# A change to a kernel

A Trainium2 kernel in raw Bass. Each change is traced through the code before it is run; then its result is given, and at the end why.

## The inputs

The reference program's inputs, by name, type and shape:

~~~text
L0_attn_x: float32 [16, 256, 128]
L0_attn_WQ_w: float32 [128, 128]
L0_attn_WQ_b: float32 [128]
L0_attn_WK_w: float32 [128, 128]
L0_attn_WK_b: float32 [128]
L0_attn_WV_w: float32 [128, 128]
L0_attn_WV_b: float32 [128]
L0_attn_Wo_w: float32 [128, 128]
L0_attn_Wo_b: float32 [128]
L0_ffn_router_w: float32 [8, 128]
L0_ffn_w_fc: float32 [8, 128, 512]
L0_ffn_b_fc: float32 [8, 512]
L0_ffn_w_proj: float32 [8, 512, 128]
L0_ffn_b_proj: float32 [8, 128]
L0_c: float32 [16, 128]
L0_wmod: float32 [128, 768]
~~~

## The kernel

This version passes the check below. Parts that the changes do not touch are left out, as marked.

~~~python
from contextlib import ExitStack
import numpy as np
import concourse.bass as bass
from concourse import mybir
F32 = mybir.dt.float32
F32R = mybir.dt.float32r
BF16 = mybir.dt.bfloat16
U32 = mybir.dt.uint32
I32 = mybir.dt.int32
ALU = mybir.AluOpType
ACT = mybir.ActivationFunctionType
AX = mybir.AxisListType.X
B, T, D = 16, 256, 128
HEADS, DK = 16, 8
P = 128
TILES = T // P
GROUPS = HEADS // 4
ROWS = 32
WAYS = ROWS // DK
UNITS = 3 * GROUPS
LAG = 7
EXPERTS, HID = 8, 512
# ... lines 23 to 30 left out
GROUP_TILES = [n * TILES for n in GROUP_B]
GROUP_FROM = [0, GROUP_TILES[0]]
# ... lines 33 to 35 left out
RING = 6
# ... lines 37 to 47 left out
class Step:
    def __init__(self, t, i=None, u=0):
        self.t, self.i, self.u = t, i, u
    def has(self, d):
        return 0 <= self.t + d < B
# ... lines 53 to 57 left out
    def wait(self, eng, sem, d, per, n):
        if self.t + d >= 0:
            eng.wait_ge(sem, self.value(d, per, n))
# ... lines 61 to 69 left out
    def pick(self, ap, axis, d):
        b = self.t + d
        if self.i is None:
            index = [slice(None)] * len(ap.shape)
            index[axis] = b
            return ap[tuple(index)]
        names = [f"x{n}" for n in range(len(ap.shape))]
        left = " ".join("(tt uu)" if n == axis else x for n, x in enumerate(names))
        right = " ".join("tt uu" if n == axis else x for n, x in enumerate(names))
        v = ap.rearrange(f"{left} -> {right}", uu=2)
        index = [slice(None)] * len(v.shape)
        index[axis] = bass.ds(self.i + b // 2, 1)
        index[axis + 1] = b % 2
        v = v[tuple(index)]
        names = [f"y{n}" for n in range(len(v.shape))]
        new = names[:axis] + [f"(y{axis} y{axis + 1})"] + names[axis + 2:]
        return v.rearrange(f"{' '.join(names)} -> {' '.join(new)}")
def steps(eng, emit):
# ... lines 88 to 90 left out
        for u in range(2):
            emit(Step(FIRST + u, i, u))
# ... lines 93 to 111 stand in the diff
assert PLACE + 2 < LONE * RING
SORT_PARTS = (0, 4, 6, 12, 16, 18, 24, 28, 30, 36, 38, 40, 40, 40, 40, 40)
assert SORT_PARTS[-1] == 2 * GROUP_TILES[0]
# ... lines 115 to 118 left out
def exp_unit(n):
    return ((n - LAG) % UNITS, -1 if n < LAG else 0)
# ... lines 121 to 133 stand in the diff
                return x, d - back
    return None
def block_program(nc, x, c_t, wmod, wqkv, bqkv, wo, bo, router, w_fc, b_fc, w_proj, b_proj,
                  cos, sin, ident, causal, route, places, blank, out):
    with ExitStack() as ctx:
        def sb(name, shape, dt=F32):
            return ctx.enter_context(nc.sbuf_tensor(name, shape, dt))
        def psum(name):
            return ctx.enter_context(nc.psum_tensor(name, [P, 512], F32))
        def sem(name):
            return ctx.enter_context(nc.semaphore(name))
        def parted(name, shapes):
            sizes = [int(np.prod(shape)) for shape in shapes]
            whole = sb(name, [P, sum(sizes)])
            parts, at = [], 0
            for shape, size in zip(shapes, sizes):
                dims = [f"x{n}" for n in range(len(shape))]
                kw = {d: v for d, v in zip(dims[1:], shape[1:])}
                parts.append(whole[:, at:at + size].rearrange(f"p ({' '.join(dims)}) -> p {' '.join(dims)}", **kw))
                at += size
            return whole, parts
        turned_a = sb("turned_a", [P, 2 * T])
# ... lines 156 to 158 left out
        wqk_s = sb("wqk_s", [P, 4, P])
# ... lines 160 to 162 left out
        ident_s = sb("ident_s", [P, P])
# ... lines 164 to 166 left out
        wqkv_s = sb("wqkv_s", [P, 384])
# ... lines 168 to 178 left out
        c_exp = sb("c_exp", [P, B])
        c_den = sb("c_den", [P, B])
# ... lines 181 to 189 stand in the diff
        x_in = [sb(f"x_in{n}", [P, TILES, D]) for n in range(2)]
        stats = sb("stats", [P, TILES, 6])
# ... lines 192 to 198 stand in the diff
        v_wide = [v_wides[:, n] for n in range(2)]
        with nc.sbuf_tensor("k_diags", [P, 2, GROUPS, 4, T], F32R) as k_diags:
# ... lines 201 to 209 left out
        maxima = sb("maxima", [P, TILES, HEADS])
        shifts = sb("shifts", [P, 2, TILES, P], F32R)
        shift_t = [sb(f"shift_t{n}", [8, T], F32R) for n in range(2)]
        probs = sb("probs", [P, 2, UNITS // GROUPS, 512])
# ... lines 214 to 218 left out
        x1 = sb("x1", [P, B, TILES, D])
# ... lines 220 to 250 left out
        def over_of(t, size):
# ... lines 252 to 257 stand in the diff
        cuts = [0]
# ... lines 259 to 266 left out
        row_in = [row_in_all[:, n] for n in range(RING)]
# ... lines 268 to 271 left out
        row_t = [x_in[0][:, n, :] for n in range(2)]
        y_bias = [x_in[1][:, 0, :], x_in[1][:, 1, :], x_res[0][:, 0, :]]
        y_pair = [t[:, n * 4 * T:(n + 1) * 4 * T].rearrange("p (b a k d) -> p b a k d", b=PAIR, a=TILES, k=2)
                  for t in (after_q, over_of(probs, 8 * T)) for n in range(2)]
# ... lines 276 to 286 stand in the diff
        names = """loaded_a loaded_b loaded_c loaded_o loaded_w gate_out gate_in zeroed ones_in
        masks_ready c_exp_done c_den_done c_sig_done silu_done mod_mm gate_mm mod_done sign_done neg_done size_done gate_done
        permuted tables_tr tables_done
        causal_done stats_done moments_done eps_done rstd_done z_done zt_done ht_done
        qk_mm rot_mm v_mm qk_turned rot_turned roped_done high_done low_done k_stacked stacked k_spread v_done
        max_mm max_done shift_high shifts_done shift_tr shift_out shift_in score_mm exp_done pv_mm heads_done
        heads_tr rsum_done attn_done attn_tr attn_t_done wo_mm wo_bias wo_gated x1_done x1_kept dve_passed pool_passed
# ... lines 294 to 296 left out
        staged_done x_turned row_t_done up_mm gelu_done down_mm y_done
        y_summed y_gated final_done written sp_passed tails_done""".split()
        S = {n: sem(n) for n in names}
# ... lines 300 to 331 left out
        def _(sp):
# ... lines 333 to 335 left out
            sp.dma_start(ident_s[:], ident).then_inc(S["loaded_b"], 16)
# ... lines 337 to 341 left out
            def emit(s):
                if s.has(3):
                    s.hold(sp, S["z_done"], 1, 2, 2, S["sp_passed"])
                    sp.dma_start(x_in[(s.t + 1) % 2][:], s.pick(x_v, 0, 3)).then_inc(x_loaded[(s.t + 1) % 2], 16)
# ... lines 346 to 349 left out
                if s.t == -1:
# ... lines 351 to 353 left out
                    sp.dma_start(gate_dram, gate_row[:]).then_inc(S["gate_out"], 16)
                if s.has(-1):
                    s.hold(sp, S["x1_done"], -3, 1, 1, S["sp_passed"])
                    sp.dma_start(x_res[(s.t - 1) % 2][:], s.pick(x_v, 0, -1)).then_inc(xres_loaded[(s.t - 1) % 2], 16)
# ... lines 358 to 376 left out
                def spread_k():
                    if s.has(1):
# ... lines 379 to 381 left out
                        for w in range(4):
                            at = slice(ROWS * w, ROWS * (w + 1))
                            sp.dma_start(k_diag[(s.t + 1) % 2][at, :, w, :].bitcast(F32), k_stack[at].bitcast(F32)).then_inc(S["k_spread"], 16)
# ... lines 385 to 419 left out
            def store(n):
                sp.wait_ge(S["final_done"], PAIR * (n + 1))
                sp.dma_start(out_v[:, PAIR * n:PAIR * (n + 1)].rearrange("p b a d -> p (b a) d"),
                             x1[:, PAIR * n:PAIR * (n + 1)].rearrange("p b a d -> p (b a) d")).then_inc(S["written"], 16)
            sp.wait_ge(S["sorted_a"], 16 * 2 * GROUP_TILES[0])
            sp.wait_ge(S["score_mm"], UNITS * B)
# ... lines 426 to 450 left out
        def _(pool):
# ... lines 452 to 479 left out
            def emit(s):
# ... lines 481 to 496 left out
                def keep_causal(g, m, d):
                    if s.has(d):
                        s.hold(pool, S["exp_done"], d, UNITS, 3 * g + 2 + m, S["pool_passed"])
# ... lines 500 to 503 left out
                        nc.gpsimd.affine_select(four, four, [[0, 4], [1, P]], ALU.is_ge, 0.0, base=0,
                                                channel_multiplier=-1).then_inc(S["causal_done"], 1)
                def rope_sum():
                    if s.has(1):
                        s.hold(pool, S["rot_turned"], 1, 2, 2, S["pool_passed"])
                        s.hold(pool, S["low_done"], 0, 1, 1, S["pool_passed"])
                        nc.gpsimd.tensor_tensor(roped[:], turned_a[:], turned_b[:], ALU.add).then_inc(S["roped_done"], 1)
                wide = [P, TILES, D]
                for n in range(UNITS):
                    if n in SELECT_AT:
# ... lines 514 to 520 stand in the diff
                            for m in range(RESIDUAL_AT - TILES_AT):
                                send(*round_of(m))
                        s.hold(pool, S["moments2_done"], -2, 2, 2, S["pool_passed"])
                        nc.gpsimd.tensor_scalar_add(var_eps2[:], moments2[:, :, 1], EPS).then_inc(S["eps2_done"], 1)
                        s.wait(pool, S["eps2_done"], -2, 1, 1)
# ... lines 526 to 532 stand in the diff
                        gate = gate_now[s.t % 2]
                        s.hold(pool, S["z2_done"], -2, 2, 2, S["pool_passed"])
                        nc.gpsimd.tensor_tensor(row_scaled[:], z2[:], gate[:, 2 * D:3 * D].rearrange("p (o d) -> p o d", o=1).broadcast_to(wide),
                                                ALU.mult).then_inc(S["row_scaled"], 1)
                        s.hold(pool, S["row_scaled"], -2, 1, 1, S["pool_passed"])
# ... lines 538 to 544 stand in the diff
                        s.wait(pool, S["z_done"], 1, 2, 2)
                        nc.gpsimd.tensor_tensor(rstd[:], var_eps[:], half_s[:], ALU.pow).then_inc(S["rstd_done"], 1)
            steps(pool, emit)
            rest = NORMALISE_AT - TILES_AT
# ... lines 549 to 566 left out
            def final(b):
                pool.wait_ge(S["y_gated"], b + 1)
                nc.gpsimd.tensor_tensor(x1[:, b], y_gated[b % 2], x1[:, b], ALU.add).then_inc(S["final_done"], 1)
# ... lines 570 to 579 left out
        def _(act_e):
            act_e.wait_ge(S["loaded_a"], 32)
            nc.scalar.activation(c_exp[:], c_s[:], ACT.Exp, scale=-1.0).then_inc(S["c_exp_done"], 1)
            def gelu(i, u):
                act_e.wait_ge(S["up_mm"], i * RING + (u + 1))
                for hc in range(HC):
                    if hc == HC - 1:
                        nc.scalar.activation(y_bias[u % 3], staged[u % 3][:, HID + HC:], ACT.Copy, scale=row_in[u][:, D:D + 1])
                    nc.scalar.activation(act[u % 2][:, hc, :], ps_sc[u % 2][:, hc * P:(hc + 1) * P], ACT.Gelu_apprx_tanh,
# ... lines 589 to 595 stand in the diff
                    turned_out(i, u + 2)
            def gap_exponential(group):
                js = slice(GROUP_FROM[group], GROUP_FROM[group] + GROUP_TILES[group])
                act_e.wait_ge(S["gap_done"], group + 1)
                nc.scalar.activation(gap_exp[:, js], gap[:, js], ACT.Exp).then_inc(S["gap_exp_done"], 1)
            def emit(s):
                def high_part():
                    s.wait(act_e, S["roped_done"], 1, 1, 1)
                    s.wait(act_e, S["stacked"], 0, STACKED, STACKED)
                    s.wait(act_e, S["k_stacked"], 0, 48, 48)
                    nc.scalar.activation(high[:].rearrange("p c t -> p (c t)"), roped[:], ACT.Copy).then_inc(S["high_done"], 1)
                def exp(u, d):
                    g, c = divmod(u, 3)
                    s.wait(act_e, S["score_mm"], d, UNITS, u + 1)
                    if c == 0 and g >= 2:
                        s.wait(act_e, S["pv_mm"], d, 4, g - 1)
                    elif c == 0:
                        s.wait(act_e, S["pv_mm"], d - 1, 4, g + 3)
                    nc.scalar.activation(probs[:, g % 2, c], ps_sc[u % 2][:], ACT.Exp, scale=SCALE).then_inc(S["exp_done"], 1)
                def heads_out(g, d):
                    s.wait(act_e, S["pv_mm"], d, 4, g + 1)
                    s.wait(act_e, S["heads_tr"], d - 1, 2, 2)
                    nc.scalar.activation(heads_t[:, g, :], ps_pv[:, 0:T], ACT.Copy).then_inc(S["heads_done"], 1)
                def shift_out(g, d):
                    s.wait(act_e, S["shift_tr"], d, 4, g + 1)
                    if g >= 2:
                        s.wait(act_e, S["shift_in"], d, 4 * SHIFTED, SHIFTED * (g - 1))
                    else:
                        s.wait(act_e, S["shift_in"], d - 1, 4 * SHIFTED, SHIFTED * (g + 3))
                    nc.scalar.activation(shift_t[g % 2][:], misc[BANK[f"sh{g}"]][0:8, 0:T], ACT.Copy).then_inc(S["shift_out"], 1)
                    s.wait(act_e, S["shift_out"], d, 4, g + 1)
                    act_e.dma_start(shift_rows_of(q_stack[(s.t + d) % 2])[:, g, :], shift_t[g % 2][:].bitcast(F32)).then_inc(S["shift_in"], 16)
                def take_out(name, d):
                    bank = misc[BANK[name]]
                    if name[:2] == "sh":
                        shift_out(int(name[2]), d)
                    elif name == "attnT":
                        s.wait(act_e, S["attn_tr"], -2, 1, 1)
# ... lines 634 to 645 stand in the diff
                        s.wait(act_e, S["router_mm"], -3, 1, 1)
                        m = s.pick(mod[:], 1, -2)
                        nc.scalar.activation(h2_now[:], bank[:, 0:T], ACT.Identity,
                                             bias=m[:, 2:3], scale=m[:, 3:4]).then_inc(S["h2_done"], 1)
                for n in range(UNITS):
                    if s.t == B + 1 and n >= TILES_AT:
                        if n == TILES_AT:
                            act_e.wait_ge(S["z_done"], 2 * B)
                            for u in range(2):
                                turned_out(0, u)
                        gelu_and_turned(*round_of(n - TILES_AT))
                    u, d = exp_unit(n)
                    if s.has(d):
# ... lines 659 to 668 stand in the diff
            steps(act_e, emit)
            for n in range(TILES_IN, LONE * RING):
# ... lines 671 to 673 left out
            with act_e.Fori(LONE, ROUNDS - 1) as i:
# ... lines 675 to 679 left out
        def _(dve):
            dve.wait_ge(S["loaded_b"], 96)
            nc.vector.tensor_copy(mask_b[:], causal_s[:, 0, :]).then_inc(S["masks_ready"], 1)
            nc.vector.tensor_copy(ident_b[:], ident_s[:]).then_inc(S["masks_ready"], 1)
# ... lines 684 to 688 left out
            def permute_halves(dst, src):
                to = dst.rearrange("p (w f i g) -> p f w i g", w=4, f=2, i=DK // 2)
                of = src.rearrange("p (g w f i) -> p f w i g", g=GROUPS, w=4, f=2)
                for f in range(2):
                    nc.vector.tensor_copy(to[:, f], of[:, 1 - f]).then_inc(S["permuted"], 1)
            bias_p = turned_a[:].rearrange("p (n c) -> p n c", n=4)
            table_p = turned_b[:].rearrange("p (n c) -> p n c", n=4)
            for n in range(2):
                for dst, src in ((wqk_s, wqkv_s), (bias_p, bqkv_s)):
# ... lines 698 to 706 left out
            nc.vector.tensor_tensor(c_silu[:], c_s[:], c_sig[:], ALU.mult).then_inc(S["silu_done"], 1)
            dve.wait_ge(S["mod_mm"], 1)
            for n in range(4):
                nc.vector.tensor_scalar_add(mod[:, :, n], ps_max[0][:, n * B:(n + 1) * B],
# ... lines 711 to 725 stand in the diff
            nc.vector.tensor_copy(rope_t[:].rearrange("p n t -> p (n t)"), ps_sc[1][:]).then_inc(S["tables_done"], 1)
            def statistics(s, d, src, st, mo, sd, md):
# ... lines 728 to 732 left out
            def normalise(s, d, src, mo, rs, zz, rd, zd, readers):
# ... lines 734 to 737 left out
                for a in range(TILES):
                    nc.vector.tensor_scalar(zz[:, a, :], src[:, a, :], mo[:, a, 0:1], rs[:, a:a + 1],
                                            ALU.subtract, ALU.mult).then_inc(S[zd], 1)
# ... lines 741 to 746 left out
            def weighted(i, u):
                dve.wait_ge(S["down_mm"], i * RING + (u + 1))
                nc.vector.scalar_tensor_tensor(out=y_out[u], in0=ps_y[u % 2][:, 0:D], scalar=row_in[u][:, D:D + 1],
                                               in1=y_bias[u % 3], op0=ALU.mult, op1=ALU.add).then_inc(S["y_done"], 1)
            def final(b):
# ... lines 752 to 762 left out
                nc.vector.tensor_tensor(y_gated[b % 2], y_sum[b % 2], gate, ALU.mult).then_inc(S["y_gated"], 1)
# ... lines 764 to 769 left out
            def first_tile():
                dve.wait_ge(S["score_mm"], UNITS * B)
# ... lines 772 to 782 left out
            def choose(group):
# ... lines 784 to 793 left out
                to = slice(js.start + group, js.stop + group)
                nc.vector.tensor_tensor(chosen[:, to], hot[:, 0, js], hot[:, 1, js], ALU.add).then_inc(S["chosen_done"], 1)
            def read_ranks(group, bank):
                dve.wait_ge(S["rank_mm"], group + 1)
                n = (GROUP_TILES[group] + 1) * EXPERTS
                to = slice(GROUP_FROM[group] + group, GROUP_FROM[group] + group + GROUP_TILES[group] + 1)
                nc.vector.tensor_copy(ranks[:, to].rearrange("p n e -> p (n e)"), bank[:, RANKS_AT:RANKS_AT + n]
                                      ).then_inc(S["ranks_read"], 1)
            def first_tiles(group):
# ... lines 803 to 818 left out
                nc.vector.tensor_tensor(share[:, 1, js], first, gap_exp[:, js],
                                        ALU.mult).then_inc(S["shared"], 1)
                dve.wait_ge(S["route_step"], done + 3)
                sq = [P, EXPERTS, EXPERTS]
                nc.vector.tensor_tensor(ahead[:], before_r.rearrange("p (e f) -> p e f", f=EXPERTS),
                                        tiles_of[:].rearrange("p (o f) -> p o f", o=1).broadcast_to(sq),
                                        ALU.mult).then_inc(S["route_step"], 1)
# ... lines 826 to 830 left out
            def place(group):
# ... lines 832 to 840 left out
                for k in range(2):
                    nc.vector.tensor_tensor(slot_hot[:, k, js], slot_all[:, js], hot[:, k, js], ALU.mult).then_inc(S["route_step"], 1)
# ... lines 843 to 847 left out
            def experts_of_tiles(group):
# ... lines 849 to 851 left out
                nc.vector.tensor_tensor(reached[:, 0:ROW_TILES[group]], tile_r[:, ts].rearrange("p (n o) -> p n o", o=1).broadcast_to(wide),
                                        base[0:1].rearrange("p (o e) -> p o e", o=1).broadcast_to(wide),
                                        ALU.is_ge).then_inc(S["route_step"], 1)
# ... lines 855 to 858 left out
            def emit(s):
                def turn_with(name, dst, at, sem_name):
                    bank = misc[BANK[name]]
                    s.wait(dve, S[f"{name}_mm"], 1, 1, 1)
                    s.wait(dve, S["roped_done"], 0, 1, 1)
                    if s.t == -1:
                        dve.wait_ge(S["tables_done"], 2)
                    for n in range(2):
                        nc.vector.scalar_tensor_tensor(
                            out=dst[:, n * T:(n + 1) * T], in0=bank[:, n * T:(n + 1) * T], scalar=bias_t[:, at + n:at + n + 1],
                            in1=rope_t[:, at // 2, :], op0=ALU.add, op1=ALU.mult).then_inc(S[sem_name], 1)
# ... lines 870 to 882 left out
                def divide(a):
# ... lines 884 to 888 left out
                    nc.vector.tensor_tensor(attn[:, a], m[:, :, 0:DK],
                                            rsum[:, a, :].rearrange("p (h o) -> p h o", o=1).broadcast_to([P, HEADS, DK]),
                                            ALU.mult).then_inc(S["attn_done"], 1)
                def residual():
# ... lines 893 to 897 left out
                    nc.vector.tensor_tensor(proj_b[:], misc[BANK["wo"]][:, 0:T].rearrange("p (a d) -> p a d", a=TILES),
# ... lines 899 to 901 left out
                    nc.vector.tensor_tensor(proj_g[:], proj_b[:], gate, ALU.mult).then_inc(S["wo_gated"], 1)
# ... lines 903 to 907 left out
                def maxima_of(m):
# ... lines 909 to 918 stand in the diff
                    if g >= 2:
# ... lines 920 to 924 left out
                    m = maxima[:, :, 4 * g:4 * g + 4]
                    v = shifts[:, g % 2, :, 0:8].rearrange("p a (w f) -> p a w f", f=2)
                    nc.vector.tensor_scalar(v[:, :, :, 0], m, -1.0, None, ALU.mult).then_inc(S["shift_high"], 1)
                    s.wait(dve, S["shift_high"], 0, 4, g + 1)
                    nc.vector.scalar_tensor_tensor(out=v[:, :, :, 1], in0=m, scalar=-1.0, in1=v[:, :, :, 0].bitcast(F32),
                                                   op0=ALU.mult, op1=ALU.subtract).then_inc(S["shifts_done"], 1)
                for n in range(UNITS):
                    if s.t == B + 1 and n >= TILES_AT:
                        if n == TILES_AT:
                            first_tile()
                        tile(*round_of(n - TILES_AT))
                    if s.has(0):
# ... lines 937 to 954 stand in the diff
                        if n == 0:
# ... lines 956 to 960 left out
                    if n == LOGITS_AT and s.has(-2):
                        s.wait(dve, S["router_mm"], -2, 1, 1)
                        if s.t == LAST:
                            read_ranks(0, misc[BANK["router"]])
                            first_tiles(0)
                            place(0)
                            experts_of_tiles(0)
# ... lines 968 to 976 stand in the diff
                        divide(1)
# ... lines 978 to 981 left out
            for n in range(TILES_IN, LONE * RING):
# ... lines 983 to 987 left out
                elif n == RANK:
                    read_ranks(1, misc[BANK["router"]])
# ... lines 990 to 1007 left out
        def _(pe):
            def take(name, s):
# ... lines 1010 to 1014 left out
                return misc[BANK[name]]
            def rank(group, bank):
                pe.wait_ge(S["chosen_done"], group + 1)
                nt = GROUP_TILES[group]
                at = GROUP_FROM[group] + group
                nc.tensor.matmul(bank[:, RANKS_AT:RANKS_AT + (nt + 1) * EXPERTS], strict[:],
                                 chosen[:, at:at + nt + 1].rearrange("p n e -> p (n e)"),
                                 start=True, stop=False, skip_group_check=True)
                for n in range(nt):
                    later = nt - n
                    last = nc.tensor.matmul(
                        bank[:, RANKS_AT + (n + 1) * EXPERTS:RANKS_AT + (nt + 1) * EXPERTS].rearrange("p (n e) -> p n e", e=EXPERTS),
                        ones[:], chosen[:, at + n:at + n + 1, :].broadcast_to([P, later, EXPERTS]),
                        start=False, stop=(n == nt - 1), skip_group_check=True)
                last.then_inc(S["rank_mm"], 1)
# ... lines 1030 to 1036 stand in the diff
                for hc in range(HC):
                    last = nc.tensor.matmul(ps_sc[u % 2][:, hc * P:(hc + 1) * P], staged[u % 3][:, hc * P:(hc + 1) * P],
                                            row_t[u % 2], start=True, stop=True)
                last.then_inc(S["up_mm"], 1)
            def down(i, u):
                pe.wait_ge(S["gelu_done"], i * (RING * HC) + (u + 1) * HC)
                for hc in range(HC):
                    last = nc.tensor.matmul(ps_y[u % 2][:, 0:D], act[u % 2][:, hc, :],
                                            staged_proj[u % 3][:, hc, :],
                                            start=(hc == 0), stop=(hc == HC - 1))
                last.then_inc(S["down_mm"], 1)
# ... lines 1048 to 1056 left out
            def first_tile():
                pe.wait_ge(S["loaded_c"], 64)
                pe.wait_ge(S["max_done"], B * UNITS)
# ... lines 1060 to 1065 stand in the diff
            pe.wait_ge(S["silu_done"], 1)
            for n, j in enumerate((0, 1, 3, 4)):
                last = nc.tensor.matmul(ps_max[0][:, n * B:(n + 1) * B], wmod_s[:, j * D:(j + 1) * D], c_silu[:],
                                        start=True, stop=True)
            last.then_inc(S["mod_mm"], 1)
            for n, j in enumerate((2, 5, 4, 3)):
                last = nc.tensor.matmul(ps_max[1][0:B, n * D:(n + 1) * D], c_silu[:], wmod_s[:, j * D:(j + 1) * D],
                                        start=True, stop=True)
            last.then_inc(S["gate_mm"], 1)
            pe.wait_ge(S["masks_ready"], 4)
            pe.wait_ge(S["permuted"], 16)
            for bank, table in ((ps_sc[0], turned_a), (ps_sc[1], turned_b)):
                for n in range(4):
                    last = nc.tensor.transpose(bank[:, n * P:(n + 1) * P], table[:, n * P:(n + 1) * P], ident_s[:])
                last.then_inc(S["tables_tr"], 1)
# ... lines 1081 to 1090 stand in the diff
                        pe.wait_ge(S["gate_done"], 3)
                        pe.wait_ge(S["zeroed"], 10)
                    if m == 0:
# ... lines 1094 to 1100 stand in the diff
                        nc.tensor.matmul(bank[:].rearrange("p (w k) -> p w k", w=4), ident_b[:],
                                         mask_b[:].rearrange("p (o k) -> p o k", o=1).broadcast_to([P, 4, P]),
                                         start=False, stop=True, skip_group_check=True).then_inc(S["max_mm"], 1)
                    else:
                        w = 2 * (c - 1)
                        nc.tensor.matmul(bank[:], q[:, g, P:T], ks[:, g, w:w + 2, :].rearrange("p w k -> p (w k)"),
                                         start=True, stop=False, skip_group_check=True)
                        nc.tensor.matmul(bank[:].rearrange("p (w k) -> p w k", w=2)[:, :, P:T], ident_b[:],
                                         mask_b[:].rearrange("p (o k) -> p o k", o=1).broadcast_to([P, 2, P]),
                                         start=False, stop=True, skip_group_check=True).then_inc(S["max_mm"], 1)
                def scores(u, d):
# ... lines 1112 to 1114 left out
                    if u >= 2:
                        s.wait(pe, S["exp_done"], d, UNITS, u - 1)
                    else:
                        s.wait(pe, S["exp_done"], d - 1, UNITS, UNITS + u - 1)
# ... lines 1119 to 1122 left out
                    if c < 2:
                        for n in range(2):
                            last = nc.tensor.matmul(bank[:, n * T:(n + 1) * T], ks[:, g, 2 * c + n, 0:P], q[:, g, :],
                                                    start=True, stop=True)
                    else:
                        for w in range(4):
                            last = nc.tensor.matmul(bank[:, w * P:(w + 1) * P], ks[:, g, w, P:T], q[:, g, P:T],
                                                    start=True, stop=True)
                    last.then_inc(S["score_mm"], 1)
                def shift_turned(g, d):
                    s.wait(pe, S["shifts_done"], d, 4, g + 1)
                    bank = take(f"sh{g}", s)
                    for a in range(TILES):
                        last = nc.tensor.transpose(bank[:, a * P:(a + 1) * P], shifts[:, g % 2, a, :].bitcast(F32), ident_s[:])
                    last.then_inc(S["shift_tr"], 1)
                def weigh(g, d):
# ... lines 1139 to 1148 left out
                    for a in range(TILES):
                        for w in range(4):
                            last = nc.tensor.matmul(
# ... lines 1152 to 1154 left out
                    last.then_inc(S["pv_mm"], 1)
                def fill(name, d):
                    if name[:2] == "sh":
                        shift_turned(int(name[2]), d)
                    elif name[:5] == "heads":
# ... lines 1160 to 1162 left out
                        for g in range(GROUPS):
                            last = nc.tensor.transpose(bank[:, g * P:(g + 1) * P],
                                                       heads_t[:, g, a * P:(a + 1) * P], ident_s[:])
                        last.then_inc(S["heads_tr"], 1)
                    elif name == "attnT":
                        s.wait(pe, S["attn_done"], -2, 2, 2)
                        bank = take(name, s)
                        for a in range(TILES):
                            last = nc.tensor.transpose(bank[:, a * P:(a + 1) * P],
# ... lines 1172 to 1178 stand in the diff
                        last.then_inc(S["zt_done"], 1)
                    elif name == "wo":
                        s.wait(pe, S["attn_t_done"], -2, 1, 1)
# ... lines 1182 to 1184 left out
                        for a in range(TILES):
                            last = nc.tensor.matmul(bank[:, a * D:(a + 1) * D], attn_t[:, a * P:(a + 1) * P], wo_s[:],
                                                    start=True, stop=True)
                        last.then_inc(S["wo_mm"], 1)
                    elif name in ("qk", "rot"):
                        s.wait(pe, S["ht_done"], 1, 1, 1)
# ... lines 1191 to 1202 stand in the diff
                        s.wait(pe, S["z2_done"], -2, 2, 2)
                        bank = take(name, s)
                        for a in range(TILES):
                            last = nc.tensor.transpose(bank[:, a * P:(a + 1) * P], z2[:, a, :], ident_s[:])
                        last.then_inc(S["z2_tr"], 1)
                    elif name == "router":
                        s.wait(pe, S["h2_done"], -2, 1, 1)
                        bank = take(name, s)
                        for a in range(TILES):
                            last = nc.tensor.matmul(bank[:, a * EXPERTS:(a + 1) * EXPERTS], h2_now[:, a * P:(a + 1) * P],
                                                    router_s[:], start=True, stop=True)
                        last.then_inc(S["router_mm"], 1)
                        if s.t == LAST:
                            rank(0, bank)
                for n in range(UNITS):
                    if s.t == B + 1 and n >= TILES_AT:
                        if n == TILES_AT:
                            first_tile()
                        tile(*round_of(n - TILES_AT))
# ... lines 1222 to 1234 stand in the diff
                if n == RANK:
                    rank(1, misc[BANK["router"]])
# ... lines 1237 to 1253 left out
    after = np.triu(np.full((P, P), MASKED, np.float32), 1)
# ... lines 1255 to 1286 left out
~~~

## The check

Each version is built for the chip and then run in the instruction-level simulator with its race detector on. The run must end, and the outputs must be finite and agree with the reference within bounds. A version can fail by a data race, a semaphore race, a deadlock, NaN or inf, wrong values, a read of memory that it has not written, or a refusal by the build. The simulator fills memory that was never written with NaN and refuses most reads of bytes that still belong to an earlier tile. The race detector takes semaphore waits and drains, with what follows from them, as order. Queue order serves between TensorE's matmuls and transposes, except in the row-tile case below; on another engine it does not order a compute instruction's write after an earlier compute instruction's read, whatever the distance. It also counts as data races, when nothing orders them, two engines on one PSUM bank and 32-partition quadrant, reads included; two matmuls from different row tiles of one tiling mode into one bank and quadrant; and two Pool instructions in which different Q7 cores both read or both write the same 16 partitions, the cores being counted from each operand's start partition. A wait on an engine's compute instruction covers its earlier compute instructions. Most reads of SBUF or PSUM bytes last written under another tensor's name are refused, padding included.

## Change 1, to the kernel above

~~~diff
--- before.py
+++ after.py
@@ -93,19 +93,21 @@
     for t in range(LAST, B + 2):
         emit(Step(t))
 USES = {
-    0: [('zT', 1), ('attnT', -2)],
-    1: [('sh3', -1), ('qk', 1)],
-    2: [('rot', 1)],
-    3: [('wo', -2)],
-    4: [('sh0', 0)],
-    7: [('sh1', 0), ('z2T', -2)],
-    9: [('router', -2), ('v', 1)],
-    10: [('sh2', 0), ('heads0', -1), ('heads1', -1)],
+    0: [('sh3', -1), ('qk', 1)],
+    1: [('rot', 1), ('attnT', -2)],
+    3: [('sh0', 0), ('wo', -2)],
+    5: [('zT', 2)],
+    6: [('sh1', 0)],
+    7: [('z2T', -2)],
+    9: [('sh2', 0), ('router', -2), ('v', 1)],
+    10: [('heads0', -1)],
+    11: [('heads1', -1)],
 }
 MISC = [use for slot in sorted(USES) for use in USES[slot]]
-assert len(MISC) % 2 == 0
-RESIDUAL_AT, NORMALISE_AT, LOGITS_AT = 4, 6, 9
-TILES_AT = 1
+BANK = {'sh3': 0, 'qk': 1, 'rot': 2, 'attnT': 0, 'sh0': 0, 'wo': 1, 'zT': 2, 'sh1': 0, 'z2T': 1,
+        'sh2': 1, 'router': 2, 'v': 0, 'heads0': 1, 'heads1': 2}
+RESIDUAL_AT, NORMALISE_AT, LOGITS_AT = 4, 6, 10
+TILES_AT = 2
 TILES_IN = UNITS - TILES_AT
 LONE = 4
 SEARCH, MARK, RANK, PLACE = (TILES_IN + n for n in range(4))
@@ -121,13 +123,11 @@
 STACKED = 16 * 4
 SPREAD = 16 * 4
 SHIFTED = 16
-BANK = {name: n % 2 for n, (name, _) in enumerate(MISC)}
 def before(name, s):
     at = [n for n, (x, _) in enumerate(MISC) if x == name][0]
-    bank = at % 2
     for back in range(0, 3):
         for n in range(len(MISC) - 1, -1, -1):
-            if n % 2 != bank or (back == 0 and n >= at):
+            if BANK[MISC[n][0]] != BANK[name] or (back == 0 and n >= at):
                 continue
             x, d = MISC[n]
             if 0 <= s.t - back + d < B:
@@ -181,9 +181,6 @@
         c_sig = sb("c_sig", [P, B])
         c_silu = sb("c_silu", [P, B])
         mod = sb("mod", [P, B, 4])
-        gate_sign = sb("gate_sign", [B, 2 * D])
-        gate_neg = sb("gate_neg", [B, 2 * D])
-        gate_size = sb("gate_size", [B, 2 * D])
         gate_row = sb("gate_row", [B, 4 * D])
         gate_now = [sb(f"gate_now{n}", [P, 4 * D]) for n in range(2)]
         gates = sb("gates", [P, B, D])
@@ -192,7 +189,7 @@
         moments = sb("moments", [P, TILES, 2])
         var_eps = sb("var_eps", [P, TILES])
         rstd = sb("rstd", [P, TILES])
-        h_t = sb("h_t", [P, T])
+        h_t = [sb(f"h_t{n}", [P, T]) for n in range(2)]
         high = sb("high", [P, 2, T], F32R)
         low = sb("low", [P, 2, T], F32R)
         v_wides = sb("v_wides", [P, 2, TILES, HEADS, ROWS])
@@ -252,6 +249,7 @@
             flat = t[:].rearrange("p " + " ".join(f"x{n}" for n in range(len(t.shape) - 1)) + " -> p ("
                                   + " ".join(f"x{n}" for n in range(len(t.shape) - 1)) + ")")
             return flat[:, 0:size]
+        gate_sign, gate_neg, gate_size = [over_of(x1, 6 * D)[0:B, n * 2 * D:(n + 1) * 2 * D] for n in range(3)]
         wmod_s = over_of(heads_t, 6 * D)
         cos_s, sin_s = [over_of(probs, 1024)[:, n * 512:(n + 1) * 512].rearrange("p (a c) -> p a c", a=TILES) for n in range(2)]
         free = after_k
@@ -276,11 +274,12 @@
         sums = next_free(4 * T).rearrange("p (n a d) -> p n a d", n=4, a=TILES)
         y_sum = [sums[:, n] for n in range(2)]
         y_gated = [sums[:, 2 + n] for n in range(2)]
-        misc = [psum(f"misc{n}") for n in range(2)]
-        ps_max = [psum(f"ps_max{n}") for n in range(3)]
+        misc = [psum(f"misc{n}") for n in range(3)]
+        ps_max = [psum(f"ps_max{n}") for n in range(2)]
         ps_sc = [psum(f"ps_sc{n}") for n in range(2)]
         ps_pv = psum("ps_pv")
         ps_y = [ps_pv, ps_max[1]]
+        ps_turn = [ps_max[0], misc[0]]
         gate_dram = nc.dram_tensor("gate_rows", [B, 4 * D], F32).ap()
         sorted_dram = nc.dram_tensor("sorted_rows", [ALL_ROW_TILES * P, ROW], F32).ap()
         result_dram = nc.dram_tensor("results", [B * T * 2, D], F32).ap()
@@ -514,7 +513,7 @@
                         keep_causal(*SELECT_AT[n])
                     if n in (0, 5, 9):
                         sort_some((0, 5, 9).index(n))
-                    if n == 4:
+                    if n == 3:
                         rope_sum()
                     if n == RESIDUAL_AT + 1 and s.has(-2):
                         if s.t == B + 1:
@@ -526,7 +525,7 @@
                         s.wait(pool, S["z2_done"], -3, 2, 2)
                         nc.gpsimd.tensor_tensor(rstd2[:], var_eps2[:], half_s[:], ALU.pow).then_inc(S["rstd2_done"], 1)
                         nc.gpsimd.tensor_copy(s.pick(x1[:], 1, -2), x1_now[:]).then_inc(S["x1_kept"], 1)
-                    if n == NORMALISE_AT + 2 and s.has(-2):
+                    if n == NORMALISE_AT + 1 and s.has(-2):
                         if s.t == B + 1:
                             for m in range(RESIDUAL_AT - TILES_AT, NORMALISE_AT - TILES_AT):
                                 send(*round_of(m))
@@ -538,7 +537,7 @@
                         nc.gpsimd.tensor_tensor(s.pick(rows_v, 1, -2)[:, :, 0:D], row_scaled[:],
                                                 gate[:, 3 * D:4 * D].rearrange("p (o d) -> p o d", o=1).broadcast_to(wide),
                                                 ALU.add).then_inc(S["rows_done"], 1)
-                    if n == 9 and s.has(2):
+                    if n == 2 and s.has(2):
                         s.hold(pool, S["moments_done"], 2, 2, 2, S["pool_passed"])
                         nc.gpsimd.tensor_scalar_add(var_eps[:], moments[:, :, 1], EPS).then_inc(S["eps_done"], 1)
                         s.wait(pool, S["eps_done"], 2, 1, 1)
@@ -589,7 +588,7 @@
                                          bias=staged[u % 3][:, HID + hc:HID + hc + 1]).then_inc(S["gelu_done"], 1)
             def turned_out(i, u):
                 act_e.wait_ge(S["x_turned"], i * RING + (u + 1))
-                nc.scalar.activation(row_t[u % 2], ps_max[2 * (u % 2)][:, 0:P], ACT.Copy).then_inc(S["row_t_done"], 1)
+                nc.scalar.activation(row_t[u % 2], ps_turn[u % 2][:, 0:P], ACT.Copy).then_inc(S["row_t_done"], 1)
             def gelu_and_turned(i, u):
                 gelu(i, u)
                 if not (isinstance(i, int) and i * RING + u + 2 >= ALL_ROW_TILES):
@@ -634,12 +633,12 @@
                         s.wait(act_e, S["wo_mm"], -3, 1, 1)
                         nc.scalar.activation(attn_t[:], bank[:, 0:T], ACT.Copy).then_inc(S["attn_t_done"], 1)
                     elif name == "zT":
-                        s.wait(act_e, S["zt_done"], 1, 1, 1)
+                        s.wait(act_e, S["zt_done"], 2, 1, 1)
                         s.wait(act_e, S["v_mm"], 0, 1, 1)
-                        if s.t == -1:
+                        if s.t == -2:
                             act_e.wait_ge(S["mod_done"], 4)
-                        m = s.pick(mod[:], 1, 1)
-                        nc.scalar.activation(h_t[:], bank[:, 0:T], ACT.Identity,
+                        m = s.pick(mod[:], 1, 2)
+                        nc.scalar.activation(h_t[s.t % 2][:], bank[:, 0:T], ACT.Identity,
                                              bias=m[:, 0:1], scale=m[:, 1:2]).then_inc(S["ht_done"], 1)
                     elif name == "z2T":
                         s.wait(act_e, S["z2_tr"], -2, 1, 1)
@@ -659,10 +658,10 @@
                         exp(u, d)
                     if n in HEADS_OUT_AT and s.has(HEADS_OUT_AT[n][1]):
                         heads_out(*HEADS_OUT_AT[n])
-                    for name, d in USES.get(n, []):
+                    for name, d in USES.get(n - 1, []):
                         if s.has(d):
                             take_out(name, d)
-                    if n == 5 and s.has(1):
+                    if n == 4 and s.has(1):
                         high_part()
                     if s.t == LAST and n == 8:
                         gap_exponential(0)
@@ -711,15 +710,15 @@
                                             float(n % 2)).then_inc(S["mod_done"], 1)
             dve.wait_ge(S["gate_mm"], 1)
             g = ps_max[1][0:B, 0:2 * D]
-            nc.vector.tensor_scalar(gate_sign[:], g, 0.0, 2.0, ALU.is_ge, ALU.mult).then_inc(S["sign_done"], 1)
-            nc.vector.tensor_scalar(gate_neg[:], g, -1.0, 0.25, ALU.mult, ALU.max).then_inc(S["neg_done"], 1)
+            nc.vector.tensor_scalar(gate_sign, g, 0.0, 2.0, ALU.is_ge, ALU.mult).then_inc(S["sign_done"], 1)
+            nc.vector.tensor_scalar(gate_neg, g, -1.0, 0.25, ALU.mult, ALU.max).then_inc(S["neg_done"], 1)
             dve.wait_ge(S["neg_done"], 1)
-            nc.vector.tensor_tensor(gate_size[:], g, gate_neg[:], ALU.max).then_inc(S["size_done"], 1)
+            nc.vector.tensor_tensor(gate_size, g, gate_neg, ALU.max).then_inc(S["size_done"], 1)
             dve.wait_ge(S["sign_done"], 1)
             dve.wait_ge(S["size_done"], 1)
             nc.vector.tensor_scalar_add(gate_row[:, 2 * D:3 * D], ps_max[1][0:B, 2 * D:3 * D], 1.0).then_inc(S["gate_done"], 1)
             nc.vector.tensor_copy(gate_row[:, 3 * D:4 * D], ps_max[1][0:B, 3 * D:4 * D]).then_inc(S["gate_done"], 1)
-            nc.vector.scalar_tensor_tensor(out=gate_row[:, 0:2 * D], in0=gate_sign[:], scalar=-1.0, in1=gate_size[:],
+            nc.vector.scalar_tensor_tensor(out=gate_row[:, 0:2 * D], in0=gate_sign, scalar=-1.0, in1=gate_size,
                                            op0=ALU.add, op1=ALU.mult).then_inc(S["gate_done"], 1)
             dve.wait_ge(S["tables_tr"], 2)
             nc.vector.tensor_copy(bias_t[:], ps_sc[0][:].rearrange("p (n c) -> p n c", n=4)[:, :, 0]).then_inc(S["tables_done"], 1)
@@ -909,10 +908,10 @@
                     g, c = divmod(m, 3)
                     s.hold(dve, S["max_mm"], 0, UNITS, m + 1, S["dve_passed"])
                     if c == 0:
-                        to, of = maxima[:, 0, 4 * g:4 * g + 4], ps_max[m % 3][:].rearrange("p (w k) -> p w k", w=4)
+                        to, of = maxima[:, 0, 4 * g:4 * g + 4], ps_max[m % 2][:].rearrange("p (w k) -> p w k", w=4)
                     else:
                         at = 4 * g + 2 * (c - 1)
-                        to, of = maxima[:, 1, at:at + 2], ps_max[m % 3][:].rearrange("p (w k) -> p w k", w=2)
+                        to, of = maxima[:, 1, at:at + 2], ps_max[m % 2][:].rearrange("p (w k) -> p w k", w=2)
                     nc.vector.tensor_reduce(to, of, AX, ALU.max).then_inc(S["max_done"], 1)
                 def shift(g):
                     s.wait(dve, S["max_done"], 0, UNITS, 3 * g + 3)
@@ -937,18 +936,18 @@
                         maxima_of(n)
                         if n in SHIFT_AT:
                             shift(SHIFT_AT[n])
+                    if n == 1 and s.has(1):
+                        turn_with("qk", turned_a, 0, "qk_turned")
                     if n == 2 and s.has(1):
-                        turn_with("qk", turned_a, 0, "qk_turned")
-                    if n == 3 and s.has(1):
                         turn_with("rot", turned_b, 2, "rot_turned")
                     if n == RESIDUAL_AT and s.has(-2):
                         residual()
                         statistics(s, -2, x1_now, stats2, moments2, "stats2_done", "moments2_done")
-                    if n == 6 and s.has(1):
+                    if n == 5 and s.has(1):
                         low_part()
                     if n == NORMALISE_AT and s.has(-2):
                         normalise(s, -2, x1_now, moments2, rstd2, z2, "rstd2_done", "z2_done", "z2_tr")
-                    if n == 8 and s.has(2):
+                    if n == 1 and s.has(2):
                         s.slot_wait(dve, x_loaded, 2)
                         statistics(s, 2, x_in[s.t % 2], stats, moments, "stats_done", "moments_done")
                     if s.t == LAST and 4 * n < GROUP_TILES[0]:
@@ -968,9 +967,9 @@
                             dve.wait_ge(S["ranks_read"], 1)
                         nc.vector.tensor_copy(s.pick(logits[:], 1, -2),
                                               misc[BANK["router"]][:, 0:TILES * EXPERTS]).then_inc(S["logits_done"], 1)
-                    if n == 9 and s.has(1):
+                    if n == 10 and s.has(1):
                         values()
-                    if n == 10 and s.has(2):
+                    if n == 3 and s.has(2):
                         normalise(s, 2, x_in[s.t % 2], moments, rstd, z, "rstd_done", "z_done", "zt_done")
                     if n == UNITS - 1 and s.has(-1):
                         divide(0)
@@ -1030,7 +1029,7 @@
             def turn(i, u):
                 n = u // RING + 1
                 pe.wait_ge(row_loaded[u % RING], i * 16 + 16 * n)
-                nc.tensor.transpose(ps_max[2 * (u % 2)][:, 0:P], row_in[u % RING][:, 0:D], ident_s[:]).then_inc(S["x_turned"], 1)
+                nc.tensor.transpose(ps_turn[u % 2][:, 0:P], row_in[u % RING][:, 0:D], ident_s[:]).then_inc(S["x_turned"], 1)
             def up(i, u):
                 pe.wait_ge(S["row_t_done"], i * RING + (u + 1))
                 pe.wait_ge(S["staged_done"], i * RING + (u + 1))
@@ -1060,6 +1059,7 @@
                 pe.wait_ge(S["exp_done"], B * UNITS)
                 pe.wait_ge(S["heads_done"], B * 4)
                 pe.wait_ge(S["shift_out"], B * 4)
+                pe.wait_ge(S["attn_t_done"], B)
                 turn(0, 0)
                 turn(0, 1)
                 up(0, 0)
@@ -1081,10 +1081,10 @@
             def emit(s):
                 def scores_for_max(m):
                     g, c = divmod(m, 3)
-                    if m >= 3:
-                        s.wait(pe, S["max_done"], 0, UNITS, m - 2)
+                    if m >= 2:
+                        s.wait(pe, S["max_done"], 0, UNITS, m - 1)
                     else:
-                        s.wait(pe, S["max_done"], -1, UNITS, UNITS + m - 2)
+                        s.wait(pe, S["max_done"], -1, UNITS, UNITS + m - 1)
                     if s.t == 0 and m == 0:
                         pe.wait_ge(S["mod_done"], 4)
                         pe.wait_ge(S["size_done"], 1)
@@ -1094,7 +1094,7 @@
                         s.wait(pe, S["stacked"], 0, STACKED, STACKED)
                         s.wait(pe, S["k_spread"], 0, SPREAD, SPREAD)
                     q, ks = q_stack[s.t % 2], k_diag[s.t % 2]
-                    bank = ps_max[m % 3]
+                    bank = ps_max[m % 2]
                     if c == 0:
                         nc.tensor.matmul(bank[:].rearrange("p (w k) -> p w k", w=4), q[:, g, 0:P], ks[:, g, :, 0:P],
                                          start=True, stop=False, skip_group_check=True)
@@ -1172,7 +1172,7 @@
                                                        attn[:, a].rearrange("p h d -> p (h d)"), ident_s[:])
                         last.then_inc(S["attn_tr"], 1)
                     elif name == "zT":
-                        s.wait(pe, S["z_done"], 1, 2, 2)
+                        s.wait(pe, S["z_done"], 2, 2, 2)
                         bank = take(name, s)
                         for a in range(TILES):
                             last = nc.tensor.transpose(bank[:, a * P:(a + 1) * P], z[:, a, :], ident_s[:])
@@ -1191,12 +1191,12 @@
                         bank = take(name, s)
                         at = 0 if name == "qk" else 2
                         for n in range(2):
-                            last = nc.tensor.matmul(bank[:, n * T:(n + 1) * T], wqk_s[:, at + n, :], h_t[:], start=True, stop=True)
+                            last = nc.tensor.matmul(bank[:, n * T:(n + 1) * T], wqk_s[:, at + n, :], h_t[(s.t + 1) % 2][:], start=True, stop=True)
                         last.then_inc(S[f"{name}_mm"], 1)
                     elif name == "v":
                         bank = take(name, s)
                         for a in range(TILES):
-                            last = nc.tensor.matmul(bank[:, a * D:(a + 1) * D], h_t[:, a * P:(a + 1) * P], wqkv_s[:, 2 * D:3 * D],
+                            last = nc.tensor.matmul(bank[:, a * D:(a + 1) * D], h_t[(s.t + 1) % 2][:, a * P:(a + 1) * P], wqkv_s[:, 2 * D:3 * D],
                                                     start=True, stop=True)
                         last.then_inc(S["v_mm"], 1)
                     elif name == "z2T":
@@ -1222,13 +1222,13 @@
                     u, d = exp_unit(n)
                     if s.has(d):
                         scores(u, d)
+                    if s.has(0):
+                        scores_for_max(n)
                     if n in PV_AT and s.has(PV_AT[n][1]):
                         weigh(*PV_AT[n])
                     for name, d in USES.get(n, []):
                         if s.has(d):
                             fill(name, d)
-                    if s.has(0):
-                        scores_for_max(n)
             steps(pe, emit)
             for n in range(TILES_IN, LONE * RING):
                 tile(*round_of(n))
~~~

### Trace

1. The diff in order.
 - USES: new slots and offsets. zT moves to slot 5 with d=2, attnT to slot 1, wo to 3, heads1 to 11.
 - An explicit BANK map over three misc banks. LOGITS_AT goes 9→10 and TILES_AT 1→2.
 - before(): compares BANK values.
 - gate_sign, gate_neg and gate_size: own tensors become views of x1.
 - h_t: two buffers.
 - PSUM: misc 2→3 banks, ps_max 3→2, new ps_turn = [ps_max[0], misc[0]].
 - Pool: rope_sum n=3, row scaling NORMALISE_AT+1, var_eps at n=2.
 - ScalarE: turned_out reads ps_turn, zT uses d=2, take_out uses slot n-1, high_part n=4.
 - VectorE: gate views, ps_max[m % 2], qk at n=1, low_part n=5, stats n=1, values n=10, normalise n=3.
 - TensorE: turn into ps_turn, first_tile gains a wait on attn_t_done, max waits m-1, h_t slots, scores_for_max before weigh and the fills.

2. PSUM totals: 3 misc + 2 ps_max + 2 ps_sc + 1 ps_pv = 8 banks of 2 KiB, the size the Trainium skill's PSUM page gives. SBUF: h_t adds 1 KiB per partition, while the three gate tensors of 256 fp32 each free 3 KiB, so it shrinks.

3. Gate views: are x1 bytes claimed by anyone else at setup? `over_of(x1, 6 * D)` covers columns 0..767, that is batches 0 to 2. VectorE writes and reads them under the name x1 before `gate_done`. The first later write is Pool's `tensor_copy(s.pick(x1[:], 1, -2), ...)` at t=2, behind `moments2_done`, an increment by a later VectorE instruction. That closes it.

4. h_t: ScalarE writes batch t+2 into `h_t[s.t % 2]`, and the readers qk, rot and v use `h_t[(s.t + 1) % 2]` for batch t+1. At t=5 batch 7 goes into slot 1, last read for batch 5. `s.wait(act_e, S["v_mm"], 0, 1, 1)` waits for batch 5's v, and v is issued after qk and rot. The Trainium skill's tensor page says matmuls complete in program order. At t=-2 the mod_done wait has moved along with the first use. Sound.

5. ps_max with two banks: m=2 reuses bank 0 and waits max_done for m-1 = 1, which is maxima_of(0). m=0 waits 11 of the previous batch, whose m=10 was the last in bank 0. m=1 waits 12, covering m=11. Counts agree.

6. Statistics at n=1: could moments be overwritten while the earlier normalise still reads them? In the same n=1, `turn_with("qk", ...)` precedes it and waits qk_mm of batch t+1, which follows ht_done, zt_done and z_done of that batch. So batch t+1's normalise is complete. Pool's var_eps at n=2 waits moments_done, and VectorE's normalise at n=3 takes its rstd. No cycle there.

7. The misc banks in a middle step:
 - bank 0: sh3 (0), attnT (1), sh0 (3), sh1 (6), v (9)
 - bank 1: qk (0), wo (3), z2T (7), sh2 (9), heads0 (10)
 - bank 2: rot (1), zT (5), router (9), heads1 (11)

 ScalarE takes out at slot + 1, and VectorE reads qk at 1, rot at 2, wo at 4, router and v at 10, heads at 11. Each evacuation comes before the next fill of its bank needs it. heads1 at slot 11 would be taken out at n=12, outside the loop, but heads are drained by VectorE's divide. The waits inside take() are on lines left out; the printed before() finds the right predecessor.

8. Moving scores_for_max ahead of the fills: at n it needs only maxima_of(n-2), and VectorE's maxima_of(n) then no longer stands behind the fills of slot n. This loosens the middle steps.

9. The tail at t = B+1 = 17, n = TILES_AT = 2. Does ps_turn[1] = misc[0] have a free bank? Its last user is attnT of batch 15, filled by TensorE at n=1 (17-2=15). TensorE's first_tile now holds `pe.wait_ge(S["attn_t_done"], B)` ahead of `turn(0, 0)`, so it needs 16.

10. Who makes the sixteenth attn_t_done? It rises by one per batch, in ScalarE's `take_out` for attnT: `nc.scalar.activation(attn_t[:], bank[:, 0:T], ACT.Copy).then_inc(S["attn_t_done"], 1)`. attnT sits in slot 1, and the ScalarE loop is now `for name, d in USES.get(n - 1, [])`, so at t=17 it runs at n=2. Before n=2 the count is 15.

11. What stands ahead of it in ScalarE's own queue at n=2? The loop body opens with
`if s.t == B + 1 and n >= TILES_AT:` / `if n == TILES_AT:` / `act_e.wait_ge(S["z_done"], 2 * B)` / `turned_out(0, u)` for u = 0, 1, then `gelu_and_turned(*round_of(n - TILES_AT))`. The take_out loop comes later in the same body. `turned_out(0, 0)` starts with `act_e.wait_ge(S["x_turned"], i * RING + (u + 1))`, which is x_turned ≥ 1.

12. Who increments x_turned? The only printed producer is `turn`, a TensorE transpose ending `.then_inc(S["x_turned"], 1)`. The first is turn(0, 0), in first_tile, after the attn_t_done wait. TensorE calls first_tile at n=2 of t=17. Could an earlier turn have run? first_tile is the start of the tile rounds, and its arguments are (0, 0) and (0, 1). x_turned is 0.

13. The cycle is closed: ScalarE waits x_turned ≥ 1 before it issues the attnT copy, and TensorE waits attn_t_done ≥ 16 before it issues the transpose that raises x_turned. Both waits sit on in-order instruction streams, and no other engine increments either semaphore in the printed lines. In the old order attnT was filled and taken out at slot 0, before TILES_AT = 1; the n-1 shift makes its take-out coincide with TILES_AT.

14. Remaining: rank(0) writes misc[2] after router, and VectorE's read_ranks precedes the logits copy, so heads1 waits for both. rank(1) also uses misc[2], idle by then. No fault found there.

15. Weighing: steps 2 to 8 and 14 give no failure before t=17. Steps 9 to 13 give a circular wait that holds on every schedule at n=2 of the last step. The forecast is a hang: TensorE and ScalarE wait on each other and the run never ends.

Verdict before the run: it deadlocks (chance of passing: 3 in 100).

### Result

The version deadlocked.

~~~text
DeadlockException: Deadlock detected!
simulate(): machine quiescent with 15 timeline(s) still parked — deadlock:
  Core 0: PE waits for ACT, ACT waits for PE.
  The program has branches, so an instruction said to be still to come may never run.
  Core 0: PE is stuck at I-7867 (EventSemaphore, just before kernel.py:1032): attn_t_done (Sem159) is 15 and mu
~~~

## Trying a fix

Step 13 found it: the message's `attn_t_done` at 15 is TensorE's wait for 16 in `first_tile`, line 1032 being `turn`; the text is cut after "mu". ScalarE must issue the attnT copy before `turned_out(0, 0)`, so its tile block belongs after `take_out`, keeping TensorE's needed wait.

~~~diff
--- before.py
+++ after.py
@@ -648,10 +648,4 @@
                                              bias=m[:, 2:3], scale=m[:, 3:4]).then_inc(S["h2_done"], 1)
                 for n in range(UNITS):
-                    if s.t == B + 1 and n >= TILES_AT:
-                        if n == TILES_AT:
-                            act_e.wait_ge(S["z_done"], 2 * B)
-                            for u in range(2):
-                                turned_out(0, u)
-                        gelu_and_turned(*round_of(n - TILES_AT))
                     u, d = exp_unit(n)
                     if s.has(d):
@@ -662,4 +656,10 @@
                         if s.has(d):
                             take_out(name, d)
+                    if s.t == B + 1 and n >= TILES_AT:
+                        if n == TILES_AT:
+                            act_e.wait_ge(S["z_done"], 2 * B)
+                            for u in range(2):
+                                turned_out(0, u)
+                        gelu_and_turned(*round_of(n - TILES_AT))
                     if n == 4 and s.has(1):
                         high_part()
~~~

At n=2 the attnT copy needs only TensorE's fill at n=1, so the count reaches 16 before ScalarE waits on `x_turned`. The later take-outs of wo, z2T and router likewise serve fills of slot n-1, ahead of TensorE's round at n, so no new cycle appears. Counts and space stay the same. The remaining risk is a fault in the tail rounds, which the hang kept from running, or in left-out lines. Chance of passing: 85 in 100.

The patched version passed the check.

The run bears out the cure: the order on ScalarE was the fault, and the tail rounds finish (the patched version was not run on a chip). The forecast's "take-outs of wo, z2T and router" is wrong: the printed `take_out` has no branch for wo or router, which VectorE reads. The attnT copy does not need "only" the fill at n=1: it also waits for batch 14's `wo_mm`, which TensorE raises at t=16, ahead of that fill. The whole change stays; ScalarE's round at n=8 now stands behind the z2T copy. Moving the block at n=2 alone would also break this cycle (not run).

## Why change 1 failed

The deciding rule is that an engine's stream cannot pass a blocked wait; it rests on the code's order and the Trainium skill's strict FIFO for ScalarE. The original kernel had neither half of the cycle: attnT was taken out at n=0, before `TILES_AT = 1`, and `first_tile` did not wait for that copy, since turns used `ps_max[0]` and `ps_max[2]`. A chip would hang too (not run).

The trace in hindsight. The forecast was right, and by the real cause: steps 9 to 13 give the cycle, and step 11 decides it.

Step 1 is false where "wo to 3" stands among moved entries: `('wo', -2)` was already in slot 3. Step 8 is false in "it needs only maxima_of(n-2)": at m=0 `scores_for_max` also waits for `stacked` and `k_spread`, each 64. Step 8 also leaves out that `weigh` and the fills of slot n now stand behind the waits of `scores_for_max`. None of this touches the finding.

Steps 7 and 14 lean on left-out lines for the waits inside `take`. The patched version keeps those bank assignments, so its run settles those doubts for the simulator.

To carry over. When a take-out moves to a later slot or another engine gains a wait on it, list in order what stands ahead of it on its own engine. Check that the take-out is issued before any wait that only instructions behind the other engine's wait can satisfy, above all in the last step.
